# A change to a kernel

A Trainium2 kernel in Tile. Each change is traced through the code before it is run; then its result is given, and at the end why.

## The inputs

From the reference program:

~~~python
kernel_name = 'mk_gnn_resnorm_d2_gnn_r8_7fda78'
def setup_inputs(seed: int=0):
    np.random.seed(seed)
    _w = jnp.asarray
    def _rec_inputs():
        import jax
        import jax.numpy as jnp
        _gk = jax.random.key(seed)
        x = -0.0002117 + 1 * jax.random.normal(jax.random.fold_in(_gk, 1), (12500, 256), jnp.float32)
        src = jax.random.randint(jax.random.fold_in(_gk, 2), (200000,), 0, 12500, jnp.int32)
        dst = jax.random.randint(jax.random.fold_in(_gk, 3), (200000,), 0, 12500, jnp.int32)
        _o = jnp.argsort(dst, stable=True)
        src = src[_o]
        dst = dst[_o]
        return (x, src, dst)
    x, src, dst = _rec_inputs()
    def _L0_gnn_setup():
        import jax, jax.numpy as jnp
        import numpy as np
        N_NODES = 12500
        N_EDGES = 200000
        D = 256
        def _sage_layer(x, src, dst, inv_deg, W_self, W_neigh, b):
            agg = jax.ops.segment_sum(x[src], dst, num_segments=N_NODES)
            mean = agg * inv_deg[:, None]
            return x @ W_self + mean @ W_neigh + b
        key = jax.random.key(seed)
        ks = jax.random.split(key, 16)
        inp = {'features': jax.random.normal(ks[0], (N_NODES, D), dtype=jnp.float32), 'src': jax.random.randint(ks[1], (N_EDGES,), 0, N_NODES, dtype=jnp.int32), 'dst': jax.random.randint(ks[2], (N_EDGES,), 0, N_NODES, dtype=jnp.int32)}
        scale = 1.0 / np.sqrt(D)
        for i in range(3):
            inp[f'W{i}_self'] = jax.random.normal(ks[3 + 4 * i], (D, D), dtype=jnp.float32) * scale
            inp[f'W{i}_neigh'] = jax.random.normal(ks[4 + 4 * i], (D, D), dtype=jnp.float32) * scale
            inp[f'b{i}'] = jnp.zeros((D,), dtype=jnp.float32)
        return inp
    _L0_gnn_all = _L0_gnn_setup()
    _L0_gnn_in = {k: v for k, v in _L0_gnn_all.items() if k in ('W0_self', 'W0_neigh', 'b0', 'W1_self', 'W1_neigh', 'b1', 'W2_self', 'W2_neigh', 'b2')}
    del _L0_gnn_all
    def _L1_gnn_setup():
        import jax, jax.numpy as jnp
        import numpy as np
        N, D_DIM, K, R = (12500, 256, 4, 16)
        E_RAND = 200000
        ETA, LAM, C = (0.5, 0.1, 0.5)
        key = jax.random.key(seed)
        k1, k2, k3, k4 = jax.random.split(key, 4)
        Z = jax.random.normal(k1, (N, D_DIM), jnp.float32)
        U = jax.random.normal(k2, (K, D_DIM, R), jnp.float32) / np.float32(np.sqrt(D_DIM))
        Dmat = jax.random.normal(k3, (D_DIM, D_DIM), jnp.float32) / np.float32(np.sqrt(D_DIM))
        head_w = jnp.ones((K,), jnp.float32) / K
        rnd = jax.random.randint(k4, (2, E_RAND), 0, N)
        loops = jnp.stack([jnp.arange(N), jnp.arange(N)])
        edge_index = jnp.concatenate([rnd, loops], axis=1)
        return {'Z': Z, 'U': U, 'Dmat': Dmat, 'head_w': head_w, 'edge_index': edge_index}
    _L1_gnn_all = _L1_gnn_setup()
    _L1_gnn_in = {k: v for k, v in _L1_gnn_all.items() if k in ('U', 'Dmat', 'head_w')}
    del _L1_gnn_all
    return {'x': x, 'src': src, 'dst': dst, 'L0_gnn_W0_self': _L0_gnn_in['W0_self'], 'L0_gnn_W0_neigh': _L0_gnn_in['W0_neigh'], 'L0_gnn_b0': _L0_gnn_in['b0'], 'L0_gnn_W1_self': _L0_gnn_in['W1_self'], 'L0_gnn_W1_neigh': _L0_gnn_in['W1_neigh'], 'L0_gnn_b1': _L0_gnn_in['b1'], 'L0_gnn_W2_self': _L0_gnn_in['W2_self'], 'L0_gnn_W2_neigh': _L0_gnn_in['W2_neigh'], 'L0_gnn_b2': _L0_gnn_in['b2'], 'L1_gnn_U': _L1_gnn_in['U'], 'L1_gnn_Dmat': _L1_gnn_in['Dmat'], 'L1_gnn_head_w': _L1_gnn_in['head_w']}
~~~

## The kernel

This version passes the check below. Parts that the changes do not touch are left out, as marked.

~~~python
from contextlib import ExitStack
import concourse.bass as bass
import concourse.tile as tile
from concourse import mybir
from concourse.bass import ds
# ... lines 6 to 11 stand in the diff
AX = mybir.AxisListType
PSUM = bass.MemoryType.PSUM
DRAM = bass.MemoryType.DRAM
SP = mybir.EngineType.SP
P = 128
NB = 125
TE = 125
GT = 14
GE = P * GT
# ... lines 21 to 26 stand in the diff
def tile_gnn_resnorm(
    ctx: ExitStack,
    tc: tile.TileContext,
    x: bass.AP,
    src: bass.AP,
    dst: bass.AP,
    w_self,
# ... lines 34 to 39 left out
):
    nc = tc.nc
    N, D = x.shape
    E = src.shape[0]
    K, _, R = u.shape
    KR = K * R
    DC = D // P
    NBLK = N // NB
# ... lines 48 to 56 stand in the diff
    const = ctx.enter_context(tc.tile_pool(name="const", bufs=1))
    ident = const.tile([P, P], F32, name="ident")
    make_identity(nc, ident)
    iota = const.tile([P, P], F32, name="iota")
    nc.gpsimd.iota(iota, pattern=[[1, P]], base=0, channel_multiplier=0,
                   allow_small_or_imprecise_dtypes=True)
    pidx = const.tile([P, 1], F32, name="pidx")
    nc.gpsimd.iota(pidx, pattern=[[0, 1]], base=0, channel_multiplier=1,
                   allow_small_or_imprecise_dtypes=True)
    npidx = const.tile([P, 1], F32, name="npidx")
    nc.vector.tensor_scalar_mul(npidx, pidx, -1.0)
    ones = const.tile([P, P], F32, name="ones")
    nc.vector.memset(ones, 1.0)
    eps_t = const.tile([P, 1], F32, name="eps_t")
    nc.vector.memset(eps_t, EPS)
    shrink = const.tile([P, 1], F32, name="shrink")
    nc.vector.memset(shrink, -0.05)
    def load_w(pool, ap, name):
        t = pool.tile([P, DC, D], F32, name=name)
# ... lines 76 to 88 stand in the diff
    gu = const.tile([KR, D], F32, name="gu")
    hmask = const.tile([KR, K], F32, name="hmask")
    with tc.tile_pool(name="prep", bufs=1) as prep, \
            tc.tile_pool(name="prep_ps", bufs=2, space=PSUM) as pps:
        dstI = prep.tile([P, NG, GT], I32, name="dstI")
        nc.vector.memset(dstI[:, NG - 1], PAD)
        nc.vector.memset(srcI[:, NG - 1], 0)
        last = (NG - 1) * GE
# ... lines 97 to 107 left out
        with nc.allow_non_contiguous_dma(reason="one element of each row"):
# ... lines 109 to 113 left out
        nc.vector.reduce_sum(vsum, viol, axis=AX.X)
        brow = prep.tile([1, NG], F32, name="brow")
        nc.vector.tensor_scalar(brow, dstI[0:1, :, 0], float(N - P), 0.0, op0=OP.min, op1=OP.max)
        nc.vector.memset(brow[:, 0:1], 0.0)
        nc.vector.tensor_copy(starts, brow)
        pb = pps.tile([P, NG], F32, name="pb", bufs=1)
        nc.tensor.matmul(pb, ones[0:1, :], brow, start=True, stop=True)
        base = prep.tile([P, NG], F32, name="base")
        nc.vector.tensor_copy(base, pb)
# ... lines 123 to 129 stand in the diff
        gap = prep.tile([P, NG], F32, name="gap")
        nc.vector.tensor_scalar(gap, delta, float(P), None, op0=OP.is_gt)
        nc.vector.reduce_sum(bad[:, 1:2], gap, axis=AX.X)
        nc.vector.tensor_scalar(bad[:, 2:3], base[:, NG - 1:], float(N - P), None, op0=OP.is_lt)
        bads = prep.tile([P, 1], F32, name="bads")
# ... lines 135 to 140 stand in the diff
        uall = const.tile([P, DC, K, R], F32, name="uall")
        for c in range(DC):
            nc.scalar.dma_start(uall[:, c], u[:, c * P:(c + 1) * P, :].rearrange("k p r -> p k r"))
        hw = prep.tile([KR, K], F32, name="hw")
        nc.scalar.dma_start(hw, head_w[None, :].to_broadcast([KR, K]))
        gram = prep.tile([P, DC, D], F32, name="gram")
        for c in range(DC):
            pt = pps.tile([P, D], F32, name="pt")
# ... lines 149 to 152 left out
        for c in range(DC):
            pt = pps.tile([P, D], F32, name="pt")
# ... lines 155 to 160 left out
        ptu = pps.tile([P, D], F32, name="pt")
# ... lines 162 to 165 left out
        nc.gpsimd.iota(hv, pattern=[[-R, K]], base=0, channel_multiplier=1,
                       allow_small_or_imprecise_dtypes=True)
        hge = prep.tile([KR, K], F32, name="hge")
        nc.vector.tensor_scalar(hge, hv, 0.0, None, op0=OP.is_ge)
        nc.vector.scalar_tensor_tensor(hmask, hv, float(R), hge, op0=OP.is_lt, op1=OP.mult)
        hmx = prep.tile([KR, 1], F32, name="hmx")
        nc.vector.tensor_reduce(hmx, hw, axis=AX.X, op=OP.max, negate=True)
        hex_ = prep.tile([KR, K], F32, name="hex_")
        nc.scalar.activation(hex_, hw, AF.Exp, bias=hmx)
        hsum = prep.tile([KR, 1], F32, name="hsum")
        nc.vector.reduce_sum(hsum, hex_, axis=AX.X)
# ... lines 177 to 181 left out
        nc.vector.reduce_sum(hrow, hsel, axis=AX.X)
        nc.vector.tensor_mul(hrow, hrow, hrec)
        nc.vector.tensor_scalar(gu, ptu[:KR, :], hrow, 0.5, op0=OP.mult, op1=OP.mult)
    def layernorm(wk, y, o):
        n = y.shape[0]
        st = wk.tile([n, nc.vector.BN_STATS_DIM], F32, name="bn_st")
        mv = wk.tile([n, nc.vector.BN_AGGR_DIM], F32, name="bn_mv")
        nc.vector.bn_stats(st, y)
        nc.vector.bn_aggr(mv, st)
        rs = wk.tile([n, 1], F32, name="bn_rs")
# ... lines 192 to 220 stand in the diff
        for c in range(DC):
# ... lines 222 to 228 stand in the diff
        for c in range(DC):
            nc.tensor.matmul(pz[:, KR:], zT[:, c], gz[:, c], start=c == 0, stop=c == DC - 1)
        nc.scalar.activation(zz[:, D:], pz[:, KR:], AF.Copy)
        return nc.vector.tensor_copy(zu, pz[:, :KR])
    def attention_post(wk, ps, zz, acc, eps=1e-16, op=OP.add):
        n = zz.shape[0]
        den = wk.tile([n, K], F32, name="den")
        nc.vector.tensor_scalar(den, acc[:, KR:AW], eps, None, op0=op)
# ... lines 237 to 241 left out
        pa = ps.tile([P, n], F32, name="pT")
        nc.tensor.transpose(pa[:KR], ag, ident[:n, :n])
        agT = wk.tile([KR, n], F32, name="agT")
        nc.scalar.activation(agT, pa[:KR], AF.Copy)
        pg = ps.tile([n, D], F32, name="pO")
        nc.tensor.matmul(pg, agT, gu, start=True, stop=True)
        g = wk.tile([n, D], F32, name="g")
        nc.vector.tensor_add(g, zz[:, D:], pg)
        nc.scalar.activation(g, g, AF.Relu, bias=shrink[:n])
# ... lines 251 to 299 stand in the diff
                pr = ps.tile([P, P], F32, name="pT")
                nc.tensor.transpose(pr[:m], rows2[:, a:a + m], ident)
# ... lines 302 to 351 stand in the diff
            nc.tensor.transpose(pt, t1, ident)
            t2 = wp.tile([1, 1], F32, name="t2")
            nc.vector.reduce_max(t2, pt, axis=AX.X)
            nc.vector.tensor_scalar(calm, t2, SMAX, None, op0=OP.is_le)
    def fast_attention():
        loads[0] = None
        H = GT // 2
# ... lines 359 to 365 stand in the diff
                load_rows(zb, z_d, g)
                zn = wk.tile([P, KR], F32, name="zn", bufs=3)
                load_rows(zn, zu_d, g)
                ohT = wk.tile([P, GT, P], F32, name="ohT", bufs=3)
                nc.sync.dma_start(ohT.rearrange("p j e -> p (j e)"),
                                  rel_d[g * GT:(g + 1) * GT, :].rearrange("j e -> (j e)")[None, :]
                                  .to_broadcast([P, GT * P]))
# ... lines 373 to 379 stand in the diff
                for a in (0, H):
                    pd = ps.tile([P, H, KR], F32, name="pD")
                    for j in range(H):
                        nc.tensor.matmul(pd[:, j], ohT[:, a + j], zn, start=True, stop=True)
                    zg, wz, wp = zs[:, a:a + H], w[:, a:a + H, :KR], w[:, a:a + H, KR:]
                    lg = wk.tile([P, H, K], F32, name="lg")
                    nc.vector.tensor_mul(wz, zg, pd)
                    nc.vector.reduce_sum(lg, wz.rearrange("p t (k r) -> p t k r", r=R), axis=AX.X)
                    nc.scalar.activation(wp, lg, AF.Exp, scale=0.25)
                    pe = ps.tile([P, H, K], F32, name="pE", bufs=1)
                    nc.scalar.activation(pe, wp, AF.Copy)
                    nc.vector.tensor_mul(wz.rearrange("p t (k r) -> p t k r", r=R),
                                         zg.rearrange("p t (k r) -> p t k r", r=R),
                                         pe.unsqueeze(3).to_broadcast([P, H, K, R]))
                pa = ps.tile([P, D], F32, name="pO")
                for j in range(GT):
# ... lines 396 to 402 stand in the diff
                o, made = attention_post(wk, ps, zb, acc, 1e-30, OP.max)
                store_rows(out, o, g, made)
    NTE = E // TE
    agg_d = dram.tile([N + TE, D + 1], F32, name="agg_d")
    max_d = dram.tile([N + TE, K], F32, name="max_d")
    acc_d = dram.tile([N + TE, AW], F32, name="acc_d")
    tril = const.tile([TE, TE], F32, name="tril")
    nc.vector.tensor_scalar(tril, iota[:TE, :TE], pidx[:TE], None, op0=OP.is_lt)
    def fill(table, width, value):
        with tc.tile_pool(name="fill", bufs=1) as wk:
# ... lines 413 to 422 left out
    def same(wk, ps, di):
        df = wk.tile([TE, 1], F32, name="df")
        nc.vector.tensor_copy(df, di)
        pt = ps.tile([TE, TE], F32, name="pS")
        nc.tensor.transpose(pt, df.to_broadcast([TE, TE]), ident[:TE, :TE])
        s = wk.tile([TE, TE], F32, name="s")
        nc.vector.tensor_scalar(s, pt, df, None, op0=OP.is_equal)
# ... lines 430 to 432 left out
        nc.vector.reduce_max(dup, low, axis=AX.X)
        spare = wk.tile([TE, 1], F32, name="spare")
        nc.vector.scalar_tensor_tensor(spare, pidx[:TE], float(N), df, op0=OP.add, op1=OP.subtract)
        at = wk.tile([TE, 1], I32, name="at")
        nc.vector.scalar_tensor_tensor(at, spare, dup, df, op0=OP.mult, op1=OP.add)
# ... lines 438 to 452 left out
    def general_sage():
        for l in range(L):
            table = x if l == 0 else hd[l - 1]
            fill(agg_d, D + 1, 0.0)
            with tc.tile_pool(name="ge", bufs=1) as wk, tc.tile_pool(name="ge_ps", bufs=1, space=PSUM) as ps:
                with tc.For_i(0, NTE, 1) as i:
                    si, di = edges(wk, i)
                    xg = wk.tile([TE, D + 1], F32, name="xg")
# ... lines 461 to 464 left out
                    s, at = same(wk, ps, di)
                    pa = ps.tile([TE, D + 1], F32, name="pA")
                    nc.tensor.matmul(pa, s, xg, start=True, stop=True)
                    new = wk.tile([TE, D + 1], F32, name="new")
                    nc.vector.tensor_add(new, cur, pa)
                    scatter(agg_d, at, new)
            with tc.tile_pool(name="gn", bufs=1) as wk, tc.tile_pool(name="gn_ps", bufs=1, space=PSUM) as ps:
# ... lines 472 to 474 left out
                    hb = wk.tile([NB, D], F32, name="hb")
# ... lines 476 to 480 left out
                        xb = wk.tile([NB, D], F32, name="xb")
                        nc.sync.dma_start(xb, x[rows, :])
                    iv = wk.tile([NB, 1], F32, name="iv")
                    nc.vector.tensor_scalar_max(iv, ab[:, D:], 1.0)
                    nc.vector.reciprocal(iv, iv)
                    hn = wk.tile([NB, D if l < L - 1 else 2 * D], F32, name="hn")
# ... lines 487 to 490 left out
                        zu = wk.tile([NB, KR], F32, name="zu")
# ... lines 492 to 497 left out
        with tc.tile_pool(name="gm", bufs=1) as wk, tc.tile_pool(name="gm_ps", bufs=1, space=PSUM) as ps:
# ... lines 499 to 511 left out
                new = wk.tile([TE, K], F32, name="new")
# ... lines 513 to 516 left out
        with tc.tile_pool(name="gs", bufs=1) as wk, tc.tile_pool(name="gs_ps", bufs=1, space=PSUM) as ps:
# ... lines 518 to 531 left out
                pa = ps.tile([TE, AW], F32, name="pA")
                nc.tensor.matmul(pa, s, w, start=True, stop=True)
                new = wk.tile([TE, AW], F32, name="new")
                nc.vector.tensor_add(new, cur, pa)
                scatter(acc_d, at, new)
        with tc.tile_pool(name="go", bufs=1) as wk, tc.tile_pool(name="go_ps", bufs=1, space=PSUM) as ps:
# ... lines 538 to 545 left out
    ok = nc.values_load(flag[0:1, 0:1], min_val=0, max_val=1)
# ... lines 547 to 580 left out
~~~

## The check

Each version is built for the chip and then run in the instruction-level simulator with its race detector on. The run must end, and the outputs must be finite and agree with the reference within bounds. A version can fail by a data race, a semaphore race, a deadlock, NaN or inf, wrong values, a read of memory that it has not written, or a refusal by the build. The simulator fills memory that was never written with NaN and refuses most reads of bytes that still belong to an earlier tile. Tile gives a tile its slot at its first write; tiles of one tag take their slots in the order in which the code first writes them, while other ready work may be reordered; a deadlock over slots is found when the kernel is built.

## Change 1, to the kernel above

~~~diff
--- before.py
+++ after.py
@@ -6,6 +6,8 @@
 from concourse.masks import make_identity
 from concourse._compat import with_exitstack
 F32 = mybir.dt.float32
+F32R = mybir.dt.float32r
+BF16 = mybir.dt.bfloat16
 I32 = mybir.dt.int32
 AF = mybir.ActivationFunctionType
 OP = mybir.AluOpType
@@ -21,6 +23,15 @@
 XW = 264
 PAD = 20000
 BIG = 1.0e30
+HV = 2
+SPH = 2
+SG = 7
+SC = P * SG
+HC = SPH * SC
+PITCH = 2048
+WIN = 48
+SLACK = 704
+ZB = 2
 SMAX = 240.0
 EPS = 1e-5
 @with_exitstack
@@ -48,9 +59,24 @@
     NG = -(-E // GE)
     L = len(w_self)
     AW = KR + K
+    ND = HV * SPH * SG
+    N0 = N - ND * P
+    NQ = -(-N // P)
+    NP = NQ * P
+    NGS = -(-(E * N0 // N + SLACK) // GE)
+    cuts = [(E * (N0 + h * HC) // N, E * (N0 + (h + 1) * HC) // N) for h in range(HV)]
+    elo, nt = [], []
+    for h, (a, b) in enumerate(cuts):
+        b = E if h == HV - 1 else b + SLACK
+        nt.append(-(-(b - (a - SLACK)) // P))
+        elo.append(b - nt[-1] * P)
+    assert NQ % 14 == 0 and NQ % ZB == 0 and HC <= PITCH and max(nt) <= 256 and N + P // 8 <= NP and NGS < NG
     assert N % NB == 0 and E % TE == 0 and D == 2 * P and KR == 64 and N + P < PAD and L > 1
     dram = ctx.enter_context(tc.tile_pool(name="dram", bufs=1, space=DRAM))
     hd = [dram.tile([N, D], F32, name=f"h{l}_d") for l in range(L - 1)]
+    hs_d = [dram.tile([NP, 2 * D], F32, name=f"hs{l}_d") for l in range(L)]
+    cnt_d = [dram.tile([NP, PITCH], BF16, name=f"cnt{h}_d") for h in range(HV)]
+    inv_d = dram.tile([N, 1], F32, name="inv_d")
     z_d = dram.tile([N, 2 * D], F32, name="z_d")
     zu_d = dram.tile([N, KR], F32, name="zu_d")
     rel_d = dram.tile([NG * GT, P], F32, name="rel_d")
@@ -76,13 +102,18 @@
         nc.scalar.dma_start(t, ap.rearrange("(c p) e -> p c e", p=P))
         return t
     def load_sage(pool, l):
-        b = pool.tile([1, D], F32, name=f"b{l}")
-        nc.scalar.dma_start(b, bias[l][None, :])
+        b = pool.tile([P, D], F32, name=f"b{l}")
+        nc.scalar.dma_start(b, bias[l][None, :].to_broadcast([P, D]))
         return load_w(pool, w_self[l], f"ws{l}"), load_w(pool, w_neigh[l], f"wn{l}"), b
     srcI = const.tile([P, NG, GT], I32, name="srcI")
     rel = const.tile([P, NG, GT], F32, name="rel")
     delta = const.tile([P, NG], F32, name="delta")
     starts = const.tile([1, NG], I32, name="starts")
+    srel = const.tile([P, NGS, GT], F32, name="srel")
+    sdelta = const.tile([P, NGS], F32, name="sdelta")
+    sstarts = const.tile([1, NGS], I32, name="sstarts")
+    kdst = [const.tile([P, WIN + nt[h] + WIN], F32, name=f"kdst{h}") for h in range(HV)]
+    ksrc = [const.tile([P, WIN + nt[h] + WIN], F32, name=f"ksrc{h}") for h in range(HV)]
     flag = const.tile([1, 1], I32, name="flag")
     calm = const.tile([1, 1], I32, name="calm")
     gz = const.tile([P, DC, D], F32, name="gz")
@@ -123,7 +154,54 @@
         nc.vector.memset(delta[:, 0:1], 0.0)
         nc.vector.tensor_sub(delta[:, 1:], base[:, 1:], base[:, :NG - 1])
         nc.vector.tensor_tensor(rel, dstI, base.unsqueeze(2).to_broadcast([P, NG, GT]), op=OP.subtract)
-        bad = prep.tile([P, 3], F32, name="bad")
+        srow = prep.tile([1, NGS], F32, name="srow")
+        nc.vector.tensor_scalar_min(srow, brow[:, :NGS], float(N0 - P))
+        nc.vector.tensor_copy(sstarts, srow)
+        pb2 = pps.tile([P, NGS], F32, name="pb", bufs=1)
+        nc.tensor.matmul(pb2, ones[0:1, :], srow, start=True, stop=True)
+        sbase = prep.tile([P, NGS], F32, name="sbase")
+        nc.vector.tensor_copy(sbase, pb2)
+        nc.vector.memset(sdelta[:, 0:1], 0.0)
+        nc.vector.tensor_sub(sdelta[:, 1:], sbase[:, 1:], sbase[:, :NGS - 1])
+        nc.vector.tensor_tensor(srel, dstI[:, :NGS], sbase.unsqueeze(2).to_broadcast([P, NGS, GT]), op=OP.subtract)
+        bad = prep.tile([P, 3 + 2 * HV], F32, name="bad")
+        for h in range(HV):
+            W = WIN + nt[h] + WIN
+            e0 = elo[h] - WIN
+            for t, ap, fill in ((kdst[h], dst, -1), (ksrc[h], src, -1)):
+                ki = prep.tile([P, W], I32, name="ki", bufs=2)
+                if h == HV - 1:
+                    nc.vector.memset(ki, fill)
+                    nc.sync.dma_start(ki[:, :W - WIN], bass.AP(ap.tensor, e0, [[nt[h], P], [1, W - WIN]]))
+                    nc.sync.dma_start(ki[:P - 1, W - WIN:], bass.AP(ap.tensor, e0 + W - WIN, [[nt[h], P - 1], [1, WIN]]))
+                else:
+                    nc.sync.dma_start(ki, bass.AP(ap.tensor, e0, [[nt[h], P], [1, W]]))
+                nc.vector.tensor_copy(t, ki)
+            kd = kdst[h]
+            many = prep.tile([P, W], F32, name="many")
+            nc.vector.tensor_tensor(many[:, :W - WIN], kd[:, WIN:], kd[:, :W - WIN], op=OP.is_equal)
+            nc.vector.reduce_sum(bad[:, 3 + h:4 + h], many[:, :W - WIN], axis=AX.X)
+            nc.vector.tensor_scalar(kd, kd, kd[:, 0:1], None, op0=OP.subtract)
+            nc.vector.tensor_scalar(many, kd, 1024.0, None, op0=OP.is_ge)
+            nc.vector.reduce_sum(bad[:, 3 + HV + h:4 + HV + h], many, axis=AX.X)
+        ends, lim = [], []
+        for h in range(HV):
+            ends.append(elo[h] - 1)
+            lim.append((N0 + h * HC, -1.0))
+            if h < HV - 1:
+                ends.append(elo[h] + nt[h] * P)
+                lim.append((N0 + (h + 1) * HC, 1.0))
+        ends.append(NGS * GE)
+        lim.append((N0, 1.0))
+        edge = prep.tile([1, len(ends)], I32, name="edge")
+        for i, e in enumerate(ends):
+            nc.sync.dma_start(edge[:, i:i + 1], dst[e:e + 1][None, :])
+        out_ = prep.tile([1, len(ends)], F32, name="out_")
+        for i, (n, sign) in enumerate(lim):
+            nc.vector.tensor_scalar(out_[:, i:i + 1], edge[:, i:i + 1], float(n), None,
+                                    op0=OP.is_ge if sign < 0 else OP.is_lt)
+        outs = prep.tile([1, 1], F32, name="outs")
+        nc.vector.reduce_sum(outs, out_, axis=AX.X)
         far = prep.tile([P, NG * GT], F32, name="far")
         nc.vector.tensor_scalar(far, rel.rearrange("p g j -> p (g j)"), float(P), None, op0=OP.is_ge)
         nc.vector.reduce_sum(bad[:, 0:1], far, axis=AX.X)
@@ -135,6 +213,7 @@
         nc.vector.reduce_sum(bads, bad, axis=AX.X)
         pv = pps.tile([1, 1], F32, name="pv", bufs=1)
         nc.tensor.matmul(pv, vsum, ones[:TE, 0:1], start=True, stop=False)
+        nc.tensor.matmul(pv, outs, ones[0:1, 0:1], start=False, stop=False)
         nc.tensor.matmul(pv, bads, ones[:, 0:1], start=False, stop=True)
         nc.vector.tensor_scalar(flag, pv, float(NG * GE - E), None, op0=OP.is_equal)
         dm = load_w(prep, dmat, "dm")
@@ -192,29 +271,36 @@
         nc.scalar.activation(rs, mv[:, 1:2], AF.Sqrt, bias=eps_t[:n])
         nc.vector.reciprocal(rs, rs)
         return nc.vector.tensor_scalar(o, y, mv[:, 0:1], rs, op0=OP.subtract, op1=OP.mult)
-    def sage_post(wk, ps, l, wts, h, agg, inv, hn, xb):
+    def sage_own(wk, ps, wts, h, alone):
         n = h.shape[0]
-        mean = wk.tile([n, D], F32, name="mean")
-        nc.scalar.activation(mean, agg, AF.Copy, scale=inv)
         pt = ps.tile([P, 2, DC, n], F32, name="pT")
+        hT = wk.tile([P, 2, DC, n], F32, name="hT")
         for c in range(DC):
             nc.tensor.transpose(pt[:, 0, c], h[:, c * P:(c + 1) * P], ident[:n, :n])
-        for c in range(DC):
-            nc.tensor.transpose(pt[:, 1, c], mean[:, c * P:(c + 1) * P], ident[:n, :n])
-        hT = wk.tile([P, 2, DC, n], F32, name="hT")
-        nc.vector.tensor_copy(hT, pt)
+        nc.vector.tensor_copy(hT[:, 0], pt[:, 0])
         po = ps.tile([n, D], F32, name="pO")
-        ws, wn, bs = wts
-        nc.tensor.matmul(po, ones[:1, :n], bs, start=True, stop=False)
-        for c in range(DC):
-            nc.tensor.matmul(po, hT[:, 0, c], ws[:, c], start=False, stop=False)
-        for c in range(DC):
-            nc.tensor.matmul(po, hT[:, 1, c], wn[:, c], start=False, stop=c == DC - 1)
+        for c in range(DC):
+            nc.tensor.matmul(po, hT[:, 0, c], wts[0][:, c], start=c == 0, stop=alone and c == DC - 1)
+        return pt, hT, po
+    def sage_end(wk, l, wts, po, hn, xb):
+        n = po.shape[0]
+        nc.vector.tensor_add(po, wts[2][:n], po)
         if l < L - 1:
             return nc.scalar.activation(hn, po, AF.Relu)
         y = wk.tile([n, D], F32, name="y")
         nc.vector.tensor_add(y, xb, po)
         return layernorm(wk, y, hn)
+    def sage_post(wk, ps, l, wts, h, agg, inv, hn, xb):
+        n = h.shape[0]
+        pt, hT, po = sage_own(wk, ps, wts, h, False)
+        mean = wk.tile([n, D], F32, name="mean")
+        nc.scalar.activation(mean, agg, AF.Copy, scale=inv)
+        for c in range(DC):
+            nc.tensor.transpose(pt[:, 1, c], mean[:, c * P:(c + 1) * P], ident[:n, :n])
+        nc.vector.tensor_copy(hT[:, 1], pt[:, 1])
+        for c in range(DC):
+            nc.tensor.matmul(po, hT[:, 1, c], wts[1][:, c], start=False, stop=c == DC - 1)
+        return sage_end(wk, l, wts, po, hn, xb), po
     def project(wk, ps, zz, zu):
         n = zz.shape[0]
         pt = ps.tile([P, DC, n], F32, name="pT")
@@ -222,7 +308,7 @@
             nc.tensor.transpose(pt[:, c], zz[:, c * P:(c + 1) * P], ident[:n, :n])
         zT = wk.tile([P, DC, n], F32, name="zT")
         nc.vector.tensor_copy(zT, pt)
-        pz = ps.tile([n, KR + D], F32, name="pO")
+        pz = ps.tile([n, KR + D], F32, name="pT")
         for c in range(DC):
             nc.tensor.matmul(pz[:, :KR], zT[:, c], uall[:, c].rearrange("p k r -> p (k r)"),
                              start=c == 0, stop=c == DC - 1)
@@ -251,49 +337,56 @@
         nc.vector.tensor_add(g, zz[:, :D], g)
         return g, layernorm(wk, g, g)
     def gather(dst_ap, table, idx):
-        nc.gpsimd.indirect_dma_start(
+        return nc.gpsimd.indirect_dma_start(
             out=dst_ap, out_offset=None, in_=table,
             in_offset=bass.IndirectOffsetOnAxis(ap=idx, axis=0))
     DATA = mybir.DependencyReason.DATA
     AFTER = mybir.DependencyInfo(mybir.DependencyClass.NoSync, DATA)
     DONE = mybir.DependencyInfo(mybir.DependencyClass.Sync, DATA)
     loads = [None]
-    def group_rows(g, after, how):
+    def group_rows(g, prior, how, first_of=starts):
         ins, (first,) = nc.values_load_multi_w_load_instructions(
-            starts[0:1, g:g + 1], engines=[SP], min_val=0, max_val=N - P,
+            first_of[0:1, g:g + 1], engines=[SP], min_val=0, max_val=N - P,
             skip_runtime_bounds_check_because="starts is held within 0 and N - P where it is made")
-        if after is not None:
+        if prior is not None:
             for i in ins:
-                tc.add_manual_dep(after.ins, i.ins.name, how, reason="short-lived registers")
+                tc.add_manual_dep(i.ins, prior.ins.name, how, reason="short-lived registers")
         return ds(first, P)
-    def load_rows(t, table, g):
-        loads[0] = nc.sync.dma_start(t, table[group_rows(g, loads[0], AFTER), :])
-    def store_rows(table, t, g, made):
-        nc.sync.dma_start(table[group_rows(g, made, DONE), :], t)
+    def load_rows(t, table, g, first_of=starts):
+        loads[0] = nc.sync.dma_start(t, table[group_rows(g, loads[0], AFTER, first_of), :])
+    def store_rows(table, t, g, made, first_of=starts):
+        nc.sync.dma_start(table[group_rows(g, made, DONE, first_of), :], t)
+    def after(first, then):
+        tc.add_manual_dep(then.ins, first.ins.name, AFTER, reason="the order of the work")
+    steps = const.tile([P, P], F32, name="steps")
+    nc.vector.tensor_scalar(steps, iota, -1.0, pidx, op0=OP.mult, op1=OP.add)
     def group_consts(cps):
-        c = cps.tile([P, 2, P], F32, name="gconst")
-        nc.vector.tensor_copy(c[:, 0], iota)
-        nc.vector.tensor_scalar(c[:, 1], iota, -1.0, pidx, op0=OP.mult, op1=OP.add)
-        return c[:, 0], c[:, 1]
-    def onehot(wk, nodes, g):
-        oh = wk.tile([P, GT, P], F32, name="oh")
-        nc.vector.tensor_tensor(oh, rel[:, g].unsqueeze(2).to_broadcast([P, GT, P]),
+        c = cps.tile([P, P], F32, name="gconst")
+        nc.vector.tensor_copy(c, iota)
+        return c
+    def onehot(wk, nodes, r, dt=F32, name="oh"):
+        oh = wk.tile([P, GT, P], dt, name=name)
+        nc.vector.tensor_tensor(oh, r.unsqueeze(2).to_broadcast([P, GT, P]),
                                 nodes.unsqueeze(1).to_broadcast([P, GT, P]), op=OP.is_equal)
         return oh
-    def carry(wk, pa, steps, g, before):
+    def carry(wk, pa, d, before):
         sh = wk.tile([P, P], F32, name="sh")
-        nc.vector.tensor_scalar(sh, steps, delta[:, g:g + 1], None, op0=OP.is_equal)
-        nc.tensor.matmul(pa, sh, before, start=False, stop=True)
+        nc.vector.tensor_scalar(sh, steps, d, None, op0=OP.is_equal)
+        return nc.tensor.matmul(pa, sh, before, start=False, stop=True)
     def fast_sage():
-        with tc.tile_pool(name="sage_w", bufs=1) as wp, \
-                tc.tile_pool(name="sage", bufs=2) as wk, \
-                tc.tile_pool(name="sage_c", bufs=1, space=PSUM) as cps, \
-                tc.tile_pool(name="sage_ps", bufs=2, space=PSUM) as ps:
+        with ExitStack() as fx:
+            wp = fx.enter_context(tc.tile_pool(name="sage_w", bufs=1))
+            wk = fx.enter_context(tc.tile_pool(name="sage", bufs=2))
+            cps = fx.enter_context(tc.tile_pool(name="sage_c", bufs=1, space=PSUM))
+            ps = fx.enter_context(tc.tile_pool(name="sage_ps", bufs=1, space=PSUM))
             wts = [load_sage(wp, l) for l in range(L)]
-            inv = wp.tile([P, NG], F32, name="inv")
+            inv = wp.tile([P, NGS], F32, name="inv")
+            invd = wp.tile([P, ND], F32, name="invd")
             top = wp.tile([P, K], F32, name="top")
             nc.vector.memset(top, 0.0)
-            nodes, steps = group_consts(cps)
+            ones16 = wp.tile([P, 1], BF16, name="ones16")
+            nc.vector.memset(ones16, 1.0)
+            nodes = group_consts(cps)
             rows2 = rel.rearrange("p g j -> p (g j)")
             for a in range(0, NG * GT, P):
                 m = min(P, NG * GT - a)
@@ -302,50 +395,295 @@
                 rt = wk.tile([P, P], F32, name="rt")
                 nc.scalar.activation(rt[:m], pr[:m], AF.Copy)
                 nc.sync.dma_start(rel_d[a:a + m, :], rt[:m])
+            hq = [t.rearrange("(p b) c -> p b c", b=NQ) for t in hs_d]
+            cq = [t.rearrange("(p b) c -> p b c", b=NQ) for t in cnt_d]
+            def clear(pool):
+                zero = pool.tile([P, NQ // 14, SC], BF16, name="zero")
+                nc.vector.memset(zero, 0.0)
+                for h in range(HV):
+                    for b in range(0, NQ, NQ // 14):
+                        for c in range(0, HC, SC):
+                            nc.scalar.dma_start(cq[h][:, b:b + NQ // 14, c:c + SC], zero)
+                zf = zero.rearrange("p b c -> p (b c)").bitcast(F32)
+                for t in hs_d:
+                    nc.scalar.dma_start(t[N:, :], zf[:NP - N, :2 * D])
+            def split(pool, psum, xt, hs):
+                n, w = xt.shape[0], xt.shape[1]
+                nc.scalar.activation(hs[:, 0], xt, AF.Copy)
+                ph = psum.tile([n, w], F32, name="ph")
+                nc.scalar.activation(ph, hs[:, 0].bitcast(F32), AF.Copy)
+                return nc.vector.tensor_tensor(hs[:, 1], xt, ph, op=OP.subtract)
+            def split_x(pool, psum, a, m):
+                xt = pool.tile([P, D], F32, name="xt")
+                nc.sync.dma_start(xt[:m], x[a:a + m, :])
+                hs = pool.tile([P, 2, D], F32R, name="hs")
+                split(pool, psum, xt[:m], hs[:m])
+                nc.sync.dma_start(hs_d[0][a:a + m, :], hs[:m].rearrange("p a d -> p (a d)").bitcast(F32))
+            def counts(pool, psum, h):
+                n = nt[h]
+                W = WIN + n
+                key = pool.tile([P, W + WIN], F32, name="key")
+                nc.vector.scalar_tensor_tensor(key, kdst[h], 16384.0, ksrc[h], op0=OP.mult, op1=OP.add)
+                mid = psum.tile([P, W], F32, name="mid")
+                nc.vector.tensor_copy(mid, key[:, WIN:])
+                old = pool.tile([P, n], F32, name="old")
+                new = pool.tile([P, n], F32, name="new")
+                nc.vector.memset(old, 0.0)
+                nc.vector.memset(new, 1.0)
+                yield
+                for w in range(1, WIN + 1):
+                    eq = psum.tile([P, W], F32, name="eq")
+                    nc.vector.tensor_tensor(eq, key[:, WIN - w:WIN - w + W], mid, op=OP.is_equal)
+                    nc.vector.tensor_add(old, old, eq[:, :n])
+                    nc.vector.tensor_add(new, new, eq[:, w:w + n])
+                    if w % 4 == 0:
+                        yield
+                col = pool.tile([P, n], F32, name="col")
+                kd = dst[elo[h] - WIN:elo[h] - WIN + n * P].rearrange("(p j) -> p j", j=n)[:, 0:1]
+                first = pool.tile([P, 1], I32, name="first")
+                with nc.allow_non_contiguous_dma(reason="one element of each row"):
+                    nc.sync.dma_start(first, kd)
+                org = pool.tile([P, 1], F32, name="org")
+                nc.vector.tensor_scalar(org, first, float(-N0 - h * HC), None, op0=OP.add)
+                nc.vector.tensor_scalar(col, kdst[h][:, WIN:W], org, None, op0=OP.add)
+                ok = pool.tile([P, n], F32, name="ok")
+                nc.vector.tensor_scalar(ok, old, 0.0, None, op0=OP.is_equal)
+                for lim, op in ((0.0, OP.is_ge), (float(HC), OP.is_lt)):
+                    nc.vector.scalar_tensor_tensor(ok, col, lim, ok, op0=op, op1=OP.mult)
+                p8 = pool.tile([P, 1], F32, name="p8")
+                pI = pool.tile([P, 1], I32, name="pI")
+                p7 = pool.tile([P, 1], F32, name="p7")
+                nc.vector.tensor_copy(pI, pidx)
+                nc.vector.tensor_scalar(pI, pI, 7, None, op0=OP.bitwise_and)
+                nc.vector.tensor_copy(p7, pI)
+                nc.vector.tensor_scalar(p8, pidx, p7, 0.125, op0=OP.subtract, op1=OP.mult)
+                nc.vector.tensor_scalar(p8, p8, float(N), None, op0=OP.add)
+                spare = pool.tile([P, n], F32, name="spare")
+                nc.vector.tensor_scalar(spare, place[:, :n], 1.0, None, op0=OP.mult)
+                nc.vector.tensor_scalar(p7, p7, 256.0, None, op0=OP.mult)
+                nc.vector.tensor_scalar(spare, spare, p7, None, op0=OP.add)
+                at = []
+                for t, u in ((ksrc[h][:, WIN:W], None), (col, spare)):
+                    d = pool.tile([P, n], F32, name="d")
+                    if u is None:
+                        nc.vector.tensor_scalar(d, t, p8, None, op0=OP.subtract)
+                        nc.vector.tensor_mul(d, d, ok)
+                        nc.vector.tensor_scalar(d, d, p8, float(PITCH), op0=OP.add, op1=OP.mult)
+                    else:
+                        nc.vector.tensor_sub(d, t, u)
+                        nc.vector.tensor_mul(d, d, ok)
+                        nc.vector.tensor_add(d, d, u)
+                    i = pool.tile([P, n], I32, name="i", bufs=2)
+                    nc.vector.tensor_copy(i, d)
+                    at.append(i)
+                nc.vector.tensor_tensor(where[h], at[0], at[1], op=OP.bitwise_or)
+                nc.vector.tensor_copy(much[h], new)
+            place = wp.tile([P, max(nt)], F32, name="place")
+            nc.gpsimd.iota(place, pattern=[[1, max(nt)]], base=0, channel_multiplier=0,
+                           allow_small_or_imprecise_dtypes=True)
+            where = [wp.tile([P, nt[h]], I32, name=f"where{h}") for h in range(HV)]
+            much = [wp.tile([P, nt[h]], BF16, name=f"much{h}") for h in range(HV)]
+            ready = []
+            mark = wp.tile([P, HV], F32, name="mark")
+            def scatter_counts(h):
+                flat = cnt_d[h].rearrange("n c -> (n c)")[:, None]
+                made = []
+                for j in range(nt[h]):
+                    i = nc.gpsimd.indirect_dma_start(
+                        out=flat, out_offset=bass.IndirectOffsetOnAxis(ap=where[h][:, j:j + 1], axis=0),
+                        in_=much[h][:, j:j + 1], in_offset=None)
+                    tc.declare_no_dep(i.ins, group=f"cnt{h}", reason="places differ")
+                    tc.add_to_no_dep_group(f"cnt{h}", i.ins)
+                    made.append(i)
+                m = nc.gpsimd.memset(mark[:, h:h + 1], 0.0)
+                for i in made:
+                    tc.add_manual_dep(m.ins, i.ins.name, DONE, reason="the table is whole")
+                ready.append(m)
+                return made
+            GD = elo[0] // GE
+            def degrees(g, before):
+                oh = onehot(wk, nodes, rel[:, g], BF16, "oh16")
+                pn = ps.tile([P, D], F32, name="pO")
+                for j in range(GT):
+                    nc.tensor.matmul(pn[:, 0:1], oh[:, j], ones16, start=j == 0,
+                                     stop=before is None and j == GT - 1)
+                if before is not None:
+                    carry(wk, pn[:, 0:1], delta[:, g:g + 1], before)
+                num = wk.tile([P, 1], F32, name="num")
+                nc.scalar.activation(num, pn[:, 0:1], AF.Copy)
+                iv = wk.tile([P, 1], F32, name="iv")
+                nc.vector.tensor_scalar_max(iv, num, 1.0)
+                made = nc.vector.reciprocal(iv, iv)
+                store_rows(inv_d, iv, g, made)
+                return num
+            def finish(l, hn, po, put):
+                if l < L - 1:
+                    hs = wk.tile([P, 2 * D], F32R, name="hs")
+                    nc.scalar.activation(hs[:, :D], po, AF.Relu)
+                    hf = hs.bitcast(F32)
+                    made = nc.vector.scalar_tensor_tensor(hs[:, D:], po, 0.0, hf[:, :D],
+                                                          op0=OP.max, op1=OP.subtract)
+                    put(hs_d[l + 1], hf, made)
+                    return
+                zu = wk.tile([P, KR], F32, name="zu")
+                made = project(wk, ps, hn, zu)
+                put(zu_d, zu, made)
+                put(z_d, hn, made)
+                sq = wk.tile([P, KR], F32, name="sq")
+                nc.scalar.activation(sq, zu, AF.Square)
+                nrm = wk.tile([P, K], F32, name="nrm")
+                nc.vector.reduce_sum(nrm, sq.rearrange("p (k r) -> p k r", r=R), axis=AX.X)
+                nc.vector.tensor_max(top, top, nrm)
+            def sweeps(l, dk, dps):
+                table = x if l == 0 else hd[l - 1]
+                for s in range(HV * SPH):
+                    h = s // SPH
+                    px = [[dps.tile([P, SC // 2], F32, name=f"px{f}{i}") for i in range(2)] for f in range(DC)]
+                    for b in range(NQ):
+                        if b % ZB == 0:
+                            c16 = dk.tile([P, ZB, SC], BF16, name="c16", bufs=4)
+                            c0 = s % SPH * SC
+                            i = nc.sync.dma_start(c16, cq[h][:, b:b + ZB, c0:c0 + SC])
+                            tc.add_manual_dep(i.ins, ready[h].ins.name, DONE, reason="the table is whole")
+                            hz = dk.tile([P, ZB, 2 * D], F32, name="hz", bufs=4)
+                            nc.sync.dma_start(hz, hq[l][:, b:b + ZB])
+                        c32 = dk.tile([P, SC], F32R, name="c32", bufs=3)
+                        nc.scalar.activation(c32, c16[:, b % ZB], AF.Copy)
+                        made = []
+                        for f in range(DC):
+                            for part in range(2):
+                                a = part * D + f * P
+                                for i in range(2):
+                                    made.append(nc.tensor.matmul(
+                                        px[f][i], hz[:, b % ZB, a:a + P].bitcast(F32R),
+                                        c32[:, i * SC // 2:(i + 1) * SC // 2],
+                                        start=b == 0 and part == 0, stop=b == NQ - 1 and part == 1))
+                        yield made
+                    aggT = dk.tile([P, DC, SC], F32, name="aggT", bufs=1)
+                    for f in range(DC):
+                        for i in range(2):
+                            nc.scalar.activation(aggT[:, f, i * SC // 2:(i + 1) * SC // 2], px[f][i], AF.Copy)
+                    for d in range(SG):
+                        at = N0 + (s * SG + d) * P
+                        rows = slice(at, at + P)
+                        hb = wk.tile([P, D], F32, name="hb", bufs=3)
+                        nc.sync.dma_start(hb, table[rows, :])
+                        xb = None
+                        if l == L - 1:
+                            xb = wk.tile([P, D], F32, name="xb")
+                            nc.sync.dma_start(xb, x[rows, :])
+                        _, _, po = sage_own(wk, ps, wts[l], hb, True)
+                        pn = ps.tile([P, D], F32, name="pO")
+                        for c in range(DC):
+                            nc.tensor.matmul(pn, aggT[:, c, d * P:(d + 1) * P], wts[l][1][:, c],
+                                             start=c == 0, stop=c == DC - 1)
+                        own = wk.tile([P, D], F32, name="own")
+                        nc.scalar.activation(own, po, AF.Copy)
+                        nc.vector.scalar_tensor_tensor(pn, pn, invd[:, s * SG + d:s * SG + d + 1], own,
+                                                       op0=OP.mult, op1=OP.add)
+                        hn = wk.tile([P, D if l < L - 1 else 2 * D], F32, name="hn")
+                        sage_end(wk, l, wts[l], pn, hn[:, :D], xb)
+                        def put(t, tile_, made):
+                            nc.sync.dma_start(t[rows, :], tile_)
+                        if l < L - 1:
+                            put(hd[l], hn, None)
+                        finish(l, hn, pn, put)
+                        yield []
+            STEPS = HV * SPH * (NQ + SG)
+            GA, GB = 16, 30
+            def due(l, g):
+                if l:
+                    return STEPS * (g + 1) // (NGS - 1)
+                if g < GA:
+                    return 0
+                if g < GB - 1:
+                    return 5 * (g + 1 - GA)
+                return 190 + (STEPS - 190) * (g + 2 - GB) // (NGS - GB)
             for l in range(L):
                 table = x if l == 0 else hd[l - 1]
                 W = D + 1 if l == 0 else D
-                before = None
-                for g in range(NG):
-                    hb = wk.tile([P, D], F32, name="hb", bufs=3)
-                    load_rows(hb, table, g)
-                    xb = None
-                    if l == L - 1:
-                        xb = wk.tile([P, D], F32, name="xb", bufs=3)
-                        load_rows(xb, x, g)
-                    oh = onehot(wk, nodes, g)
-                    xg = wk.tile([P, GT, XW], F32, name="xg", bufs=4)
+                before, num, last, counted = None, None, None, 0
+                with ExitStack() as lx:
+                    steps_, done = None, 0
                     if l == 0:
-                        nc.vector.memset(xg[:, :, D:W], 1.0)
-                    for j in range(GT):
-                        gather(xg[:, j, :D], table, srcI[:, g, j:j + 1])
-                    pa = ps.tile([P, D + 1], F32, name="pA")
-                    for j in range(GT):
-                        nc.tensor.matmul(pa[:, :W], oh[:, j], xg[:, j, :W],
-                                         start=j == 0, stop=g == 0 and j == GT - 1)
-                    if g:
-                        carry(wk, pa[:, :W], steps, g, before[:, :W])
-                    agg = wk.tile([P, D + 1], F32, name="agg")
-                    nc.scalar.activation(agg[:, :W], pa[:, :W], AF.Copy)
-                    before = agg
-                    if l == 0:
-                        deg = wk.tile([P, 1], F32, name="deg")
-                        nc.vector.tensor_scalar_max(deg, agg[:, D:], 1.0)
-                        nc.vector.reciprocal(inv[:, g:g + 1], deg)
-                    hn = wk.tile([P, D if l < L - 1 else 2 * D], F32, name="hn")
-                    made = sage_post(wk, ps, l, wts[l], hb, agg[:, :D], inv[:, g:g + 1], hn[:, :D], xb)
-                    if l < L - 1:
-                        store_rows(hd[l], hn, g, made)
+                        tk = lx.enter_context(tc.tile_pool(name="tabs", bufs=1))
+                        tps = lx.enter_context(tc.tile_pool(name="tabs_ps", bufs=1, space=PSUM))
+                        clear(tk)
+                        side = [counts(tk, tps, h) for h in range(HV)]
+                        xrows = list(range(0, N, P))
                     else:
-                        zu = wk.tile([P, KR], F32, name="zu")
-                        made = project(wk, ps, hn, zu)
-                        store_rows(zu_d, zu, g, made)
-                        store_rows(z_d, hn, g, made)
-                        sq = wk.tile([P, KR], F32, name="sq")
-                        nc.scalar.activation(sq, zu, AF.Square)
-                        nrm = wk.tile([P, K], F32, name="nrm")
-                        nc.vector.reduce_sum(nrm, sq.rearrange("p (k r) -> p k r", r=R), axis=AX.X)
-                        nc.vector.tensor_max(top, top, nrm)
+                        dk = lx.enter_context(tc.tile_pool(name="dense", bufs=2))
+                        dps = lx.enter_context(tc.tile_pool(name="dense_ps", bufs=1, space=PSUM))
+                        steps_ = sweeps(l, dk, dps)
+                    for g in range(NGS):
+                        if l == 0 and g in (GA, GB):
+                            made = scatter_counts(0 if g == GA else 1)
+                            after(last, made[0])
+                            last = made[-1]
+                        hb = wk.tile([P, D], F32, name="hb", bufs=3)
+                        load_rows(hb, table, g, sstarts)
+                        xb = None
+                        if l == L - 1:
+                            xb = wk.tile([P, D], F32, name="xb")
+                            load_rows(xb, x, g, sstarts)
+                        oh = onehot(wk, nodes, srel[:, g])
+                        xg = wk.tile([P, GT, XW], F32, name="xg", bufs=3)
+                        if l == 0:
+                            nc.vector.memset(xg[:, :, D:W], 1.0)
+                        for j in range(GT):
+                            i = gather(xg[:, j, :D], table, srcI[:, g, j:j + 1])
+                            if j == 0 and l == 0 and g in (GA, GB):
+                                after(last, i)
+                            last = i
+                        pa = ps.tile([P, D + 1], F32, name="pA")
+                        for j in range(GT):
+                            end = nc.tensor.matmul(pa[:, :W], oh[:, j], xg[:, j, :W],
+                                                   start=j == 0, stop=g == 0 and j == GT - 1)
+                        if g:
+                            end = carry(wk, pa[:, :W], sdelta[:, g:g + 1], before[:, :W])
+                        if l == 0:
+                            deg = wk.tile([P, 1], F32, name="deg")
+                            nc.vector.tensor_scalar_max(deg, pa[:, D:], 1.0)
+                            nc.vector.reciprocal(inv[:, g:g + 1], deg)
+                        hn = wk.tile([P, D if l < L - 1 else 2 * D], F32, name="hn")
+                        made, po = sage_post(wk, ps, l, wts[l], hb, pa[:, :D], inv[:, g:g + 1], hn[:, :D], xb)
+                        before = wk.tile([P, D + 1], F32, name="agg")
+                        nc.scalar.activation(before[:, :W], pa[:, :W], AF.Copy)
+                        if l < L - 1:
+                            store_rows(hd[l], hn, g, made, sstarts)
+                        finish(l, hn, po, lambda t, tile_, made: store_rows(t, tile_, g, made, sstarts))
+                        if l == 0:
+                            for _ in range(1 if g < GA else 2):
+                                if counted < NG - GD:
+                                    num = degrees(GD + counted, num)
+                                    counted += 1
+                                    if counted == NG - GD:
+                                        nc.sync.dma_start(invd, inv_d[N0:, :].rearrange("(d p) o -> p (d o)", p=P))
+                            for _ in range(2):
+                                if side and next(side[0], True):
+                                    side.pop(0)
+                            for _ in range(7):
+                                if xrows:
+                                    a = xrows.pop(0)
+                                    split_x(tk, tps, a, min(P, N - a))
+                            if g == GA - 1:
+                                assert not side and not xrows
+                                lx.close()
+                                dk = lx.enter_context(tc.tile_pool(name="dense", bufs=2))
+                                dps = lx.enter_context(tc.tile_pool(name="dense_ps", bufs=1, space=PSUM))
+                                steps_ = sweeps(l, dk, dps)
+                        first = True
+                        while steps_ and done < due(l, g):
+                            made = next(steps_, None)
+                            if made is None:
+                                steps_ = None
+                                break
+                            done += 1
+                            if made and first:
+                                after(end, made[0])
+                                first = False
+                    for _ in steps_ or ():
+                        pass
             t1 = wp.tile([P, 1], F32, name="t1")
             nc.vector.reduce_max(t1, top, axis=AX.X)
             pt = ps.tile([1, P], F32, name="pT")
@@ -359,7 +697,7 @@
         with tc.tile_pool(name="att", bufs=2) as wk, \
                 tc.tile_pool(name="att_c", bufs=1, space=PSUM) as cps, \
                 tc.tile_pool(name="att_ps", bufs=2, space=PSUM) as ps:
-            nodes, steps = group_consts(cps)
+            nodes = group_consts(cps)
             before = None
             for g in range(NG):
                 zb = wk.tile([P, 2 * D], F32, name="zb", bufs=3)
@@ -373,7 +711,7 @@
                 zs = wk.tile([P, GT, KR], F32, name="zs", bufs=4)
                 for j in range(GT):
                     gather(zs[:, j], zu_d, srcI[:, g, j:j + 1])
-                oh = onehot(wk, nodes, g)
+                oh = onehot(wk, nodes, rel[:, g])
                 nc.scalar.activation(ohT, ohT, AF.Abs, bias=npidx)
                 nc.scalar.activation(ohT, ohT, AF.Relu, scale=-1.0, bias=1.0)
                 w = wk.tile([P, GT, AW], F32, name="w")
@@ -396,7 +734,7 @@
                     nc.tensor.matmul(pa[:, :AW], oh[:, j], w[:, j],
                                      start=j == 0, stop=g == 0 and j == GT - 1)
                 if g:
-                    carry(wk, pa[:, :AW], steps, g, before)
+                    carry(wk, pa[:, :AW], delta[:, g:g + 1], before)
                 acc = wk.tile([P, AW], F32, name="acc")
                 nc.scalar.activation(acc, pa[:, :AW], AF.Copy)
                 before = acc
~~~

### Trace

1. Hunks in order.
- Dtypes and constants: F32R, BF16, HV=2, SPH=2, SG=7, SC=896, HC=1792, PITCH=2048, WIN=48, SLACK=704.
- Derived sizes, and DRAM tables `hs_d`, `cnt_d`, `inv_d`.
- `load_sage`: bias becomes [P, D]. New consts `srel`, `sdelta`, `sstarts`, `kdst`, `ksrc`.
- prep: `srow`, `pb2`, window loads, `bad` widened to 7 columns, `edge`/`outs`, and one more matmul into `pv`.
- `sage_post` is split into `sage_own`/`sage_end`; `pz` moves to tag pT.
- `add_manual_dep` arguments change places; `after`, `steps`, `onehot`, `carry` are reworked.
- `fast_sage`: count tables, degrees, sweeps, PSUM pool with bufs=1, interleaved schedule.
- Attention: new call signatures only.

2. Sizes. ND=28 and N0=12500-3584=8916. NQ=98 and NP=12544. NG=112. NGS=ceil((142656+704)/1792)=80. cuts are (142656,171328) and (171328,200000). nt=[235,230], elo=[141952,170560]. The asserts hold: 98%14=0, 98%2=0, 1792<=2048, 235<=256, 12516<=12544, 80<112.

3. Do the window loads stay inside dst? h=0: e0=141904 and W=331; the last row ends at 141904+127*235+331=172080. h=1: e0=170512; the first DMA ends at 170512+29210+278=200000 exactly. The second covers 127 rows and ends at 199818. The last row's tail keeps the memset -1. Closed.

4. All seven columns of `bad` are written: 0, 1, 2 by lines that stay, 3..4 and 5..6 by the loop. The four `ends` are 141951, 172032, 170559, 143360, each paired with its `lim`. `outs` and `ones[0:1,0:1]` are [1,1], and `start=False, stop=False` lies between start and stop. A failing condition only selects the general path.

5. Are the keys exact? Spans below 1024 give 1023*16384+12499, below 2^24. Only the padded tail is negative, and it matches no real edge. `old[i]` adds `key[48+i-w]==key[48+i]`; `new[i]` reads `eq[w+i]`, the later duplicate. Both halos are 48 wide and `many` rejects equal destinations 48 apart, so duplicates across partition rows are seen. `kd[:, 0:1]` is both scalar and part of the in-place output; the scalar is a per-partition operand applied to the whole instruction, though how the overlap is treated the Trainium skill does not say.

6. Scatter addresses. A good edge writes src*2048+col, col<1792. Others go to row 12500+p//8, column 256*(p%8)+j, at most 1792+234=2026. Products reach about 25.6M but are multiples of 2048, hence exact in fp32; the column enters by integer OR. No address repeats, which the Trainium skill's DMA page demands within one indirect scatter.

7. Are unwritten table bytes read? `clear` writes columns 0..1791 for all 98 blocks; sweeps read `c0:c0+SC`, c0 0 or 896. Spare rows hold finite counts, and the matching `hs_d` rows 12500..12543 are zeroed by `zf[:NP - N, :2 * D]`. Rows 0..12499 of `hs_d[0]` come from 98 `split_x` calls, within 16*7=112. For later layers, 80 groups cover rows below 8916 and the dense blocks cover 8916..12499. Both layouts put row p*98+b on partition p. Closed.

8. Do the generators finish by `g == GA - 1`? Each `counts` yields 1+12 times and ends on call 14; two need 28, and the loop has room for 32. The assert holds. `where` and `much` live in `wp` and survive `lx.close()`.

9. Schedule. STEPS=4*105=420. At g=15 due is 0; g=16 gives 5; g=28 gives 65; g=29 gives 194; g=30 gives 199. Half 1 starts after step 210, so `ready[1]`, appended at g=30, exists. Degrees start at GD=79 and need 33 calls: 16 by g=15, the last at g=24, where `invd` is loaded. The first dense epilogue is step 99, at g=29. `invd` is written first.

10. Direction of manual edges. The old form passed `after.ins, i.ins.name`; the new passes the later instruction first. Is that a cycle? The description of `issue_after` says it adds an edge to `ins` from each instruction queued behind it, so "from" is the dependent. Under that reading `m` waits for the scatters and `c16` waits for `m`: forward. Register loads wait for the previous load or for `made`, also forward. In the opposite reading c16, m and the scatter would form a ring, but the wording supports the first.

11. Scatter ordering. Members of group `cnt0` have no edges to each other; addresses differ by step 6. `clear` is outside the group. The memset waits with DONE on every scatter and every c16 load waits on the memset, so completion semaphores order the read. `after(last, made[0])` and `after(last, i)` follow program order on one queue.

12. PSUM banks: gconst 1, pT, pO, pA 3; tabs mid, eq, ph 3, in all 7. Dense: px00..px11 at 448*4=1792 bytes are 4, in all 8. This fits exactly. `pz` is 320 fp32, one bank.

13. pO has one slot: in `sweeps`, `pn`'s matmul comes before `own` reads `po`. Does it lock? `own` is ScalarE and needs only `po`, so it can run while PE waits for the slot; `po` is then released. In the fast path `po` ends in `finish`, which takes only pT. `project`: `pt` is released by the zT copy before `pz`. `pa` is released by deg, mean and the agg copy, none of which needs a later pA. No ring.

14. Operands. `scalar_tensor_tensor(pn, pn, invd, own)` and the `hs[:, D:]` line each have one PSUM tensor. GpSimd touches only SBUF and DRAM. The bf16 and F32R outputs are in SBUF. The matmul pairs F32R with F32R, 448 columns. The high part is rounded by the F32R write and the remainder by the second, so the bitcast of `hz` loses little.

15. Space per partition. const about 30.3K bytes, `wp` about 19.6K, `wk` about 97.5K (xg 3*14784=44352, oh 14336), dense 14336+16384+10752+7168=48640. About 196K bytes, against about 212,800. Fits.

16. Values near the seam. `srow` is capped at 8788; 8788+128=8916, so edges for dense nodes get `srel`>=128 and drop out. Degrees starting at edge 141568 see all of node 8916's edges, because dst[141951]<8916 is checked. `inv_d` overlapping stores are ordered by tile tracking before `invd` is read.

17. Is the `invd` load allowed? `inv_d[N0:, :].rearrange("(d p) o -> p (d o)")` has innermost step 128, and no `allow_non_contiguous_dma` surrounds it on the printed lines, unlike the load of `first`. An enclosing permission might stand in the omitted lines, and whether the builder demands one here is not shown. By the Trainium skill's DMA page such a pattern is one descriptor per element: legal, slow. It stays a risk.

18. The general path: `sage_post` now returns a pair, and its call is in omitted lines. Bias `wts[2][:n]` fits n=125.

19. Weighing. No certain fault was found. The riskiest new access is the count-table load after unordered scatters, closed by `tc.add_manual_dep(i.ins, ready[h].ins.name, DONE, ...)`. Among the remaining doubts are the strided `invd` load and the edge direction. The forecast is a pass.

Verdict before the run: it passes the check (chance of passing: 68 in 100).

### Result

The version passed the check. It also gave the right result on a Trainium2 chip.

## Why change 1 passed

A near version deadlocked:

~~~text
DeadlockException: Deadlock detected!
Tile xg_4987 (needed by I-4988, InstMemset from kernel.py::632) is waiting for a slot of tag 'xg' (without tag= or offset=, a tile's tag is its name) of pool 'sage' (bufs=3); all of that tag's slots are held by xg_3695, xg_4541, xg_4768.
Tile sh_4600 (needed by I-4601, InstTensorScalarPtr from kernel.py::374) is waiting for a slot of tag 'sh' (without tag= or offset=, a tile's tag is its name) of pool 'sage' (bufs=2); all of that tag's slots are held by sh_3754, sh_3808.
[cut]
~~~

From that version to this one:

~~~diff
--- before.py
+++ after.py
@@ -345,11 +345,11 @@
     DONE = mybir.DependencyInfo(mybir.DependencyClass.Sync, DATA)
     loads = [None]
-    def group_rows(g, after, how, first_of=starts):
+    def group_rows(g, prior, how, first_of=starts):
         ins, (first,) = nc.values_load_multi_w_load_instructions(
             first_of[0:1, g:g + 1], engines=[SP], min_val=0, max_val=N - P,
             skip_runtime_bounds_check_because="starts is held within 0 and N - P where it is made")
-        if after is not None:
+        if prior is not None:
             for i in ins:
-                tc.add_manual_dep(after.ins, i.ins.name, how, reason="short-lived registers")
+                tc.add_manual_dep(i.ins, prior.ins.name, how, reason="short-lived registers")
         return ds(first, P)
     def load_rows(t, table, g, first_of=starts):
@@ -358,5 +358,5 @@
         nc.sync.dma_start(table[group_rows(g, made, DONE, first_of), :], t)
     def after(first, then):
-        tc.add_manual_dep(first.ins, then.ins.name, AFTER, reason="the order of the work")
+        tc.add_manual_dep(then.ins, first.ins.name, AFTER, reason="the order of the work")
     steps = const.tile([P, P], F32, name="steps")
     nc.vector.tensor_scalar(steps, iota, -1.0, pidx, op0=OP.mult, op1=OP.add)
@@ -498,5 +498,5 @@
                 m = nc.gpsimd.memset(mark[:, h:h + 1], 0.0)
                 for i in made:
-                    tc.add_manual_dep(i.ins, m.ins.name, DONE, reason="the table is whole")
+                    tc.add_manual_dep(m.ins, i.ins.name, DONE, reason="the table is whole")
                 ready.append(m)
                 return made
@@ -545,5 +545,5 @@
                             c0 = s % SPH * SC
                             i = nc.sync.dma_start(c16, cq[h][:, b:b + ZB, c0:c0 + SC])
-                            tc.add_manual_dep(ready[h].ins, i.ins.name, DONE, reason="the table is whole")
+                            tc.add_manual_dep(i.ins, ready[h].ins.name, DONE, reason="the table is whole")
                             hz = dk.tile([P, ZB, 2 * D], F32, name="hz", bufs=4)
                             nc.sync.dma_start(hz, hq[l][:, b:b + ZB])
~~~

The place most easily broken is the direction of `add_manual_dep`. The instruction given first is the one that waits; the one given by name goes ahead. The wording on `issue_after` points that way, and the two runs agree.

Here `after` passes `then.ins, first.ins.name`. The `mark` memset waits for every scatter, and each `c16` load waits for `ready[h]`. All these edges run forward in the code.

In the near version they ran backwards. `after(end, made[0])` made a group's closing matmul wait for a dense matmul written later. Each scatter waited for `m`, and `m` waited for the `c16` loads of all layers. Those loads read what the scatters write, which closes a ring.

The message shows only the symptom: `xg` has all 3 slots held and `sh` both of its 2. Matmuls and carries that cannot be placed would keep those slots, and held-back gathers would do the same for `xg`. Which edge stopped the scheduler first is likely the `after` edges or the count-table ring; the message names neither.

The old kernel had the reversed form too, but only in `group_rows`. There the register loads needed only `starts`, on the printed lines, so the earlier load or `made` could wait for them without a ring.

The trace in hindsight. The forecast was right. Step 10 decided it: it took the first argument as the dependent and said that the opposite reading would ring `c16`, `m` and the scatter. Steps 9 and 11 add that `ready[1]` exists in time and that the load follows the scatters.

Recounted: 235 and 230 columns, 80 groups, 420 steps, 33 degree calls, 8 banks, 48640 bytes of dense tiles.

Step 10 was an inference from the wording on `issue_after`; the pair of runs now supports it. The result settles for this build that the strided `invd` load of step 17 and the in-place scalar of step 5 are accepted. Step 18 rested on left-out lines, and whether the general path was run is not shown.

To carry over. When a change adds or turns manual dependency edges, write down for each which argument waits and which goes first, then look for a ring with the tracked data edges and with slots held by the waiting instructions. A reversed edge can pass while its target depends only on early data, so an old passing use does not prove the direction.
